# A change to a kernel

A Trainium2 kernel in Tile for eight cores. Each change is traced through the code before it is run; then its result is given, and at the end why.

## The inputs

From the reference program:

~~~python
kernel_name = 'mk_adaln_d2_jaxref_r8_fe2360'
~~~

The reference program's inputs, by name, type and shape, before any split over the cores:

~~~text
L0_attn_x: bfloat16 [8, 512, 128]
L0_attn_w_qkv: bfloat16 [384, 128]
L0_attn_w_proj: bfloat16 [128, 128]
L0_attn_b_proj: bfloat16 [128]
L0_ffn_gamma: bfloat16 [128]
L0_ffn_beta: bfloat16 [128]
L0_ffn_Wg: bfloat16 [8, 128]
L0_ffn_W1: bfloat16 [8, 128, 512]
L0_ffn_b1: bfloat16 [8, 512]
L0_ffn_W2: bfloat16 [8, 512, 128]
L0_ffn_b2: bfloat16 [8, 128]
L0_c: bfloat16 [8, 128]
L0_wmod: bfloat16 [128, 768]
L1_attn_Wq: bfloat16 [128, 128]
L1_attn_bq: bfloat16 [128]
L1_attn_Wk: bfloat16 [128, 128]
L1_attn_bk: bfloat16 [128]
L1_attn_Wv: bfloat16 [128, 1024]
L1_attn_bv: bfloat16 [1024]
L1_attn_gamma: bfloat16 [128]
L1_attn_beta: bfloat16 [128]
L1_ffn_gate_w: bfloat16 [8, 128]
L1_ffn_expert_w: bfloat16 [8, 128, 128]
L1_c: bfloat16 [8, 128]
L1_wmod: bfloat16 [128, 768]
~~~

## The kernel

This version passes the check below. Parts that the changes do not touch are left out, as marked.

~~~python
import contextlib
import concourse.tile as tile
from concourse import mybir
import concourse.bass as bass
F32 = mybir.dt.float32
BF = mybir.dt.bfloat16
U32 = mybir.dt.uint32
I32 = mybir.dt.int32
A = mybir.AluOpType
AF = mybir.ActivationFunctionType
ET = mybir.EngineType
X = mybir.AxisListType.X
# ... lines 13 to 20 left out
def kernel(tc, ins, outs):
    nc = tc.nc
    V, S, G, T, Y = nc.vector, nc.scalar, nc.gpsimd, nc.tensor, nc.sync
    with contextlib.ExitStack() as st:
        sp = st.enter_context(tc.sbuf_pool(name="sb", bufs=1))
        def sb(shape, dt, name):
            return sp.tile(shape, dt, name=name)
        def after(first, then):
            tc.add_manual_dep(then.ins, first.ins.name, NoSync, reason="order")
        S.preload_act_table_set("natural_log_exp_and_others")
        xt = sb([128, 4, 128], BF, "xt")
        cc_ = sb([128, 2], BF, "cc_")
        wmod = sb([128, 2, 768], BF, "wmod")
        wqkv = sb([128, 3, 128], BF, "wqkv")
        wpr = sb([128, 128], BF, "wpr")
        W1 = sb([128, 8, 512], BF, "W1")
        W2 = sb([128, 8, 4, 128], BF, "W2")
        rows = sb([8, 2, 128], BF, "rows")
        b1r = sb([1, 4096], BF, "b1r")
        b2r = sb([8, 128], BF, "b2r")
        colb = sb([128, 6], BF, "colb")
        bvc = sb([128, 8], BF, "bvc")
        wq = sb([128, 3, 128], BF, "wq")
        wv = sb([128, 1024], BF, "wv")
        ew = sb([128, 8, 128], BF, "ew")
# ... lines 46 to 53 stand in the diff
        S.dma_start(out=W1[:, 0:4], in_=ins["L0_ffn_W1"][0:4].rearrange("e d f -> d e f"))
        Y.dma_start(out=rows[:, 0, :], in_=ins["L0_ffn_Wg"][:, :])
        Y.dma_start(out=b2r[:], in_=ins["L0_ffn_b2"][:, :])
        S.dma_start(out=W1[:, 4:8], in_=ins["L0_ffn_W1"][4:8].rearrange("e d f -> d e f"))
        Y.dma_start(out=cc_[:, 1:2], in_=ins["L1_c"].rearrange("a d -> d a"))
        Y.dma_start(out=wmod[:, 1, :], in_=ins["L1_wmod"][:, :])
        Y.dma_start(out=W2[:, 0:4], in_=ins["L0_ffn_W2"][0:4].rearrange("e (k p) d -> p e k d", p=128))
        Y.dma_start(out=wv[:], in_=ins["L1_attn_Wv"][:, :])
        Y.dma_start(out=W2[:, 4:8], in_=ins["L0_ffn_W2"][4:8].rearrange("e (k p) d -> p e k d", p=128))
        Y.dma_start(out=wq[:, 0, :], in_=ins["L1_attn_Wq"][:, :])
        Y.dma_start(out=wq[:, 1, :], in_=ins["L1_attn_Wk"][:, :])
        Y.dma_start(out=ew[:], in_=ins["L1_ffn_expert_w"].rearrange("e f h -> f e h"))
        Y.dma_start(out=rows[:, 1, :], in_=ins["L1_ffn_gate_w"][:, :])
        ident = sb([128, 128], BF, "ident")
        V.memset(ident[:], 0.0)
        G.affine_select(out=ident[:], in_=ident[:], pattern=[[-1, 128]], compare_op=A.not_equal, fill=1.0, base=0, channel_multiplier=1)
        for i, n in enumerate(["L0_ffn_gamma", "L0_ffn_beta"]):
# ... lines 71 to 74 left out
        G.affine_select(out=mk3, in_=mk3, pattern=[[-8, 16], [0, 8]], compare_op=A.is_ge, fill=0.0, base=0, channel_multiplier=1)
        G.affine_select(out=mk3, in_=mk3, pattern=[[8, 16], [0, 8]], compare_op=A.is_ge, fill=0.0, base=7, channel_multiplier=-1)
        col(4, "L0_attn_b_proj")
        e127 = sb([128, 1], F32, "e127")
        V.memset(e127[:], 0.0)
        G.affine_select(out=e127[:], in_=e127[:], pattern=[[0, 1]], compare_op=A.not_equal, fill=1.0, base=-127, channel_multiplier=1)
        eps = sb([128, 2], F32, "eps")
        V.memset(eps[:, 0:1], 1e-5)
        V.memset(eps[:, 1:2], 1e-6)
        mhalf = sb([128, 2], F32, "mhalf")
        V.memset(mhalf[:], -0.5)
        L127 = sb([128, 128], BF, "L127")
        V.memset(L127[:], 0.0)
# ... lines 88 to 95 stand in the diff
            return pp.tile([128, 512], dt, name="b1", tag="b1", bufs=2)
        silh = sb([128, 2, 2], BF, "silh")
# ... lines 98 to 104 stand in the diff
            V.tensor_scalar_max(sc[:, 0:1], cc_[:, l:l + 1], -80.0)
            S.activation(out=sc[:, 1:2], in_=sc[:, 0:1], func=AF.Exp, scale=-1.0)
            sd = sb([128, 2], F32, "sd%d" % l)
            V.tensor_scalar_add(sd[:, 0:1], sc[:, 1:2], 1.0)
            V.reciprocal(out=sd[:, 1:2], in_=sd[:, 0:1])
            sil = sb([128, 1], F32, "sil%d" % l)
            V.tensor_tensor(out=sil[:], in0=sd[:, 1:2], in1=cc_[:, l:l + 1], op=A.mult)
            V.tensor_copy(out=silh[:, l, 0:1], in_=sil[:])
            V.tensor_tensor(out=silh[:, l, 1:2], in0=sil[:], in1=silh[:, l, 0:1], op=A.subtract)
            mp = pp.tile([128, 6, 2], F32, name="mp", tag="b1", bufs=2)
            for j in range(6):
                T.matmul(mp[:, j, :], lhsT=wmod[:, l, j * 128:(j + 1) * 128], rhs=silh[:, l, :], start=True, stop=True)
            V.tensor_reduce(out=mod[l][:], in_=mp[:], axis=X, op=A.add)
            V.tensor_scalar_add(modp[l][:], mod[l][:, 1::3], 1.0)
            sg = sb([128, 2], F32, "sg%d" % l)
            V.tensor_scalar(out=sg[:], in0=mod[l][:, 2::3], scalar1=0.0, scalar2=2.0, op0=A.is_ge, op1=A.mult)
            mg = sb([128, 2], F32, "mg%d" % l)
            V.scalar_tensor_tensor(out=mg[:], in0=mod[l][:, 2::3], scalar=-1.0, in1=mod[l][:, 2::3], op0=A.mult, op1=A.max)
            V.tensor_scalar_max(mg[:], mg[:], 0.25)
            V.scalar_tensor_tensor(out=gg[l][:], in0=sg[:], scalar=-1.0, in1=mg[:], op0=A.add, op1=A.mult)
        def mod_rows(l):
            mb = sb([128, 3], BF, "mb%d" % l)
            c0 = 4 - 3 * l
            V.tensor_copy(out=mb[:, 0:1], in_=mod[l][:, c0:c0 + 1])
            V.tensor_copy(out=mb[:, 1:2], in_=mod[l][:, c0 - 1:c0])
            V.tensor_copy(out=mb[:, 2:3], in_=gg[l][:, 1 - l:2 - l])
            pr = psb()
            for i in range(3):
                T.matmul(pr[:, i * 128:(i + 1) * 128], lhsT=mb[:, i:i + 1].to_broadcast([128, 128]), rhs=ident[:], start=True, stop=True)
            V.tensor_scalar_add(rbb[l][:, 0, :], pr[:, 0:128], 1.0)
            S.copy(out=rbb[l][:, 1, :], in_=pr[:, 128:256])
            S.copy(out=rbg[l][:], in_=pr[:, 256:384])
        def stats(src, cs, nm):
            n = len(cs)
# ... lines 139 to 145 stand in the diff
            r = sb([128, n], F32, nm + "r")
            v = sb([128, n], F32, nm + "v")
            if pool:
                G.tensor_scalar(out=v[:], in0=mv[:, :, 1], scalar1=1e-5, scalar2=None, op0=A.add)
                G.tensor_tensor(out=r[:], in0=v[:], in1=mhalf[:, 0:n], op=A.pow)
            else:
# ... lines 152 to 165 stand in the diff
            T.transpose(out=pw[:, j * 128:(j + 1) * 128], in_=wqkv[:, j, :], identity=ident[:])
        V.tensor_copy(out=wT[:].rearrange("p a b -> p (a b)"), in_=pw[:, 0:384])
        hT = sb([128, 512], BF, "hT")
        pt = psb(BF)
        for c in range(4):
            T.transpose(out=pt[:, c * 128:(c + 1) * 128], in_=xh[:, c, :], identity=ident[:])
        V.tensor_scalar(out=hT[:], in0=pt[:], scalar1=modp[0][:, 0:1], scalar2=mod[0][:, 0:1], op0=A.mult, op1=A.add)
        def elu1(ps, name):
            e = sb([128, 512], BF, name + "e")
            S.activation(out=e[:], in_=ps[:], func=AF.Relu, scale=-1.0)
            e2 = sb([128, 512], BF, name + "e2")
            S.activation(out=e2[:], in_=e[:], func=AF.Exp, scale=-1.0)
            q = sb([128, 512], BF, name + "r")
            V.tensor_scalar_max(q[:], ps[:], 0.0)
            o = sb([128, 512], BF, name)
            V.tensor_tensor(out=o[:], in0=q[:], in1=e2[:], op=A.add)
            return o
        pk = pp.tile([128, 1024], F32, name="pk", tag="up", bufs=2)
        for c in range(4):
            T.matmul(pk[:, c * 128:(c + 1) * 128], lhsT=hT[:, c * 128:(c + 1) * 128], rhs=wT[:, 1, :], start=True, stop=True)
        for c in range(4):
            T.matmul(pk[:, 512 + c * 128:512 + (c + 1) * 128], lhsT=hT[:, c * 128:(c + 1) * 128], rhs=wT[:, 2, :], start=True, stop=True)
        pq = pp.tile([128, 1024], F32, name="pq", tag="up", bufs=2)
        T.matmul(pq[:, 0:512], lhsT=wT[:, 0, :], rhs=hT[:], start=True, stop=True)
# ... lines 190 to 192 left out
        S.copy(out=va[:, :, 0:128], in_=pk[:, 512:1024].rearrange("p (c d) -> p c d", c=4))
        pkv = psb()
        for c in range(4):
            T.matmul(pkv[:, 0:129], lhsT=kf[:, c * 128:(c + 1) * 128], rhs=va[:, c, :], start=(c == 0), stop=(c == 3))
        qf = elu1(pq[:, 0:512], "qf")
        kvs = sb([128, 2, 128], BF, "kvs")
        ks = sb([128, 1], F32, "ks")
# ... lines 200 to 205 stand in the diff
        T.transpose(out=pwp[:, 0:128], in_=wps[:], identity=ident[:])
        wpT = sb([128, 128], BF, "wpT")
        S.copy(out=wpT[:], in_=pwp[:, 0:128])
        bpd = sb([128, 128], BF, "bpd")
        bpc = sb([128, 1], F32, "bpc")
        V.tensor_tensor(out=bpc[:], in0=gg[0][:, 0:1], in1=colb[:, 4:5], op=A.mult)
        V.tensor_scalar(out=bpd[:], in0=ident[:], scalar1=bpc[:], scalar2=None, op0=A.mult)
        pnd = pp.tile([128, 1024], F32, name="pnd", tag="up", bufs=2)
        x1 = sb([128, 4, 128], F32, "x1")
# ... lines 215 to 217 left out
        T.matmul(pnd[:, 512:1024], lhsT=kvs[:, 1, :], rhs=qf[:], start=True, stop=True)
        T.matmul(pnd[:, 0:512], lhsT=kvs[:, 0, :], rhs=qf[:], start=True, stop=True)
        for hf in range(2):
            sl = slice(hf * 256, hf * 256 + 256)
            S.activation(out=z1[:, sl], in_=pnd[:, 512 + hf * 256:768 + hf * 256], func=AF.Ln, bias=eps[:, 1:2])
            S.activation(out=z[:, sl], in_=z1[:, sl], func=AF.Exp, scale=-1.0)
            V.tensor_tensor(out=oT[:, sl], in0=pnd[:, sl], in1=z[:, sl], op=A.mult)
            px = psb()
            for i in range(2):
                c = 2 * hf + i
# ... lines 228 to 281 stand in the diff
            if m is None:
                V.tensor_copy(out=dst[:], in_=p[:, 0:8])
                return
            t = sb([128, 8], BF, "gateT%d" % i)
            V.tensor_copy(out=t[:], in_=p[:, 0:8])
# ... lines 287 to 301 stand in the diff
        lg = sb([128, 4, 8], F32, "lg")
        V.tensor_copy(out=lg[:], in_=pl[:])
        m8 = sb([128, 4, 8], F32, "m8")
        i8 = sb([128, 4, 8], U32, "i8")
        for c in range(4):
            V.max(out=m8[:, c, :], in_=lg[:, c, :])
        m8d = sb([128, 4, 8], F32, "m8d")
        V.tensor_tensor(out=m8d[:], in0=m8[:], in1=m8[:, :, 0:1].to_broadcast([128, 4, 8]), op=A.subtract)
        th = sb([128, 4, 8], F32, "th")
# ... lines 311 to 323 stand in the diff
        ex = sb([128, 4, 8], F32, "ex")
        V.scalar_tensor_tensor(out=ex[:], in0=th[:], scalar=1.0, in1=td[:], op0=A.add, op1=A.mult)
        zz = sb([128, 4], F32, "zz")
        V.tensor_reduce(out=zz[:], in_=ex[:], axis=X, op=A.add)
        dn = sb([128, 4], F32, "dn")
        V.tensor_tensor(out=dn[:], in0=ex[:, :, 0], in1=ex[:, :, 1], op=A.add)
        V.scalar_tensor_tensor(out=dn[:], in0=zz[:], scalar=1e-9, in1=dn[:], op0=A.mult, op1=A.add)
        V.reciprocal(out=dn[:], in_=dn[:])
        g12 = sb([128, 4, 2], F32, "g12")
        V.tensor_tensor(out=g12[:], in0=ex[:, :, 0:2], in1=dn[:].unsqueeze(2).to_broadcast([128, 4, 2]), op=A.mult)
        gts = sb([128, 4, 8], F32, "gts")
        ga1 = sb([128, 4, 8], F32, "ga1")
        ga2 = sb([128, 4, 8], F32, "ga2")
        V.tensor_tensor(out=ga1[:], in0=oh1[:], in1=g12[:, :, 0:1].to_broadcast([128, 4, 8]), op=A.mult)
        V.tensor_tensor(out=ga2[:], in0=oh2[:], in1=g12[:, :, 1:2].to_broadcast([128, 4, 8]), op=A.mult)
# ... lines 339 to 375 stand in the diff
                T.transpose(out=pg[0:8, i * 128:(i + 1) * 128], in_=gtb[:, 2 * hf + i, :], identity=ident[:])
            V.tensor_copy(out=gT[:, hf * 256:hf * 256 + 256], in_=pg[0:8, 0:256])
            pb = psb()
            for i in range(2):
                c = 2 * hf + i
                T.matmul(pb[:, i * 128:(i + 1) * 128], lhsT=gT[:, c * 128:(c + 1) * 128], rhs=b2s[:], start=True, stop=True)
                V.tensor_tensor(out=acc[c][:], in0=pb[:, i * 128:(i + 1) * 128], in1=acc[c][:], op=A.add)
        up(0, 0)
        for e in range(1, 8):
            up(0, e)
            down(0, e - 1)
# ... lines 387 to 391 left out
        mod_rows(1)
        for i, n in ((2, "L1_attn_gamma"), (3, "L1_attn_beta"), (5, "L1_attn_bq")):
            col(i, n)
        M1 = fold_matrix(2, "M1")
        G.dma_start(out=bvc[:], in_=ins["L1_attn_bv"].rearrange("(d k) -> d k", k=8))
        w4 = sb([128, 128, 4], F32, "w4")
        wv3 = wv[:].rearrange("p (a b) -> p a b", b=8)
        G.tensor_tensor(out=w4[:], in0=wv3[:, :, 0:4], in1=wv3[:, :, 4:8], op=A.add)
        w2_ = sb([128, 128, 2], F32, "w2_")
        G.tensor_tensor(out=w2_[:], in0=w4[:, :, 0:2], in1=w4[:, :, 2:4], op=A.add)
        G.tensor_tensor(out=wq[:, 2, :], in0=w2_[:, :, 0], in1=w2_[:, :, 1], op=A.add)
        bvs = sb([128, 1], F32, "bvs")
        V.tensor_reduce(out=bvs[:], in_=bvc[:], axis=X, op=A.add)
        bqf = sb([128, 1], F32, "bqf")
        V.tensor_copy(out=bqf[:], in_=colb[:, 5:6])
        bd = sb([128, 3, 128], BF, "bd")
        V.tensor_scalar(out=bd[:, 0, :], in0=ident[:], scalar1=bqf[:], scalar2=None, op0=A.mult)
        V.memset(bd[:, 1, :], 0.0)
        V.tensor_scalar(out=bd[:, 2, :], in0=ident[:], scalar1=bvs[:], scalar2=None, op0=A.mult)
        pwq = psb()
        T.matmul(pwq[:, 0:384], lhsT=M1[:], rhs=wq[:].rearrange("p a b -> p (a b)"), start=True, stop=False)
        T.matmul(pwq[:, 0:384], lhsT=L127[:], rhs=bd[:].rearrange("p a b -> p (a b)"), start=False, stop=True)
        wqp = sb([128, 2, 8, 32], BF, "wqp")
        V.memset(wqp[:], 0.0)
        G.affine_select(out=wqp[:, 1, :, 16:17], in_=wqp[:, 1, :, 16:17], pattern=[[0, 8], [0, 1]], compare_op=A.not_equal, fill=1.0, base=-127, channel_multiplier=1)
        V.tensor_scalar(out=wqp[:, :, :, 0:16], in0=pwq[:, 0:256].rearrange("p (w h k) -> p w h k", w=2, h=8), scalar1=0.5, scalar2=None, op0=A.mult)
        wvf = sb([128, 128], BF, "wvf")
        S.copy(out=wvf[:], in_=pwq[:, 256:384])
        ews = sb([128, 8, 128], BF, "ews")
        V.tensor_scalar(out=ews[:], in0=ew[:], scalar1=gg[1][:, 1:2], scalar2=None, op0=A.mult)
        dgb = sb([128, 128], F32, "dgb")
        V.tensor_scalar(out=dgb[:], in0=ident[:], scalar1=gg[1][:, 1:2], scalar2=None, op0=A.mult)
        ewT = sb([128, 8, 128], BF, "ewT")
        for hh in range(2):
            p = psb(BF)
# ... lines 427 to 434 stand in the diff
        G.affine_select(out=hsel[:], in_=hsel[:], pattern=[[-128, 2], [32, 8]], compare_op=A.is_ge, fill=0.0, base=15, channel_multiplier=-1)
        rowm = sb([128, 4], F32, "rowm")
        V.memset(rowm[:], 0.0)
# ... lines 438 to 590 stand in the diff
                cc.wait_inc(cc.sems[c], 16, acquire=[every[c][:]])
                Y.dma_start(out=outs[0][:, c * 128:(c + 1) * 128, :].rearrange("r p d -> p r d"), in_=every[c][:])
~~~

## The check

Each version is built for the chip and then run in the instruction-level simulator with its race detector on. The run must end, and the outputs must be finite and agree with the reference within bounds. A version can fail by a data race, a semaphore race, a deadlock, NaN or inf, wrong values, a read of memory that it has not written, or a refusal by the build. The simulator fills memory that was never written with NaN and refuses most reads of bytes that still belong to an earlier tile. Tile gives a tile its slot at its first write; tiles of one tag take their slots in the order in which the code first writes them, while other ready work may be reordered; a deadlock over slots is found when the kernel is built.

## Change 1, to the kernel above

~~~diff
--- before.py
+++ after.py
@@ -46,8 +46,8 @@
         def col(i, n):
             G.dma_start(out=colb[:, i:i + 1], in_=ins[n].rearrange("(d a) -> d a", a=1))
         Y.dma_start(out=cc_[:, 0:1], in_=ins["L0_c"].rearrange("a d -> d a"))
-        Y.dma_start(out=xt[:], in_=ins["L0_attn_x"][0].rearrange("(c p) d -> p c d", p=128))
-        S.dma_start(out=wmod[:, 0, :], in_=ins["L0_wmod"][:, :])
+        S.dma_start(out=xt[:], in_=ins["L0_attn_x"][0].rearrange("(c p) d -> p c d", p=128))
+        Y.dma_start(out=wmod[:, 0, :], in_=ins["L0_wmod"][:, :])
         Y.dma_start(out=wqkv[:], in_=ins["L0_attn_w_qkv"].rearrange("(j p) d -> p j d", p=128))
         S.dma_start(out=wpr[:], in_=ins["L0_attn_w_proj"][:, :])
         Y.dma_start(out=b1r[:], in_=ins["L0_ffn_b1"].rearrange("(a e) f -> a (e f)", a=1))
@@ -88,8 +88,8 @@
         V.memset(L127[:, 127:128], 1.0)
         onesb = sb([128, 128], BF, "onesb")
         V.memset(onesb[:], 1.0)
-        iota8 = sb([128, 8], F32, "iota8")
-        G.iota(iota8[:], pattern=[[1, 8]], base=0, channel_multiplier=0, allow_small_or_imprecise_dtypes=True)
+        iota8 = sb([128, 8], U32, "iota8")
+        G.iota(iota8[:], pattern=[[1, 8]], base=0, channel_multiplier=0)
         ph = st.enter_context(contextlib.ExitStack())
         pp = ph.enter_context(tc.psum_pool(name="ps", bufs=1))
         def psb(dt=F32):
@@ -98,7 +98,7 @@
         mod = [sb([128, 6], F32, "mod%d" % l) for l in range(2)]
         modp = [sb([128, 2], F32, "modp%d" % l) for l in range(2)]
         gg = [sb([128, 2], F32, "gg%d" % l) for l in range(2)]
-        rbb = [sb([128, 2, 128], BF, "rbb%d" % l) for l in range(2)]
+        rbb = [sb([128, 2, 128], F32, "rbb%d" % l) for l in range(2)]
         rbg = [sb([128, 128], F32, "rbg%d" % l) for l in range(2)]
         def mod_layer(l):
             sc = sb([128, 2], F32, "sc%d" % l)
@@ -139,7 +139,8 @@
             s6 = sb([128, n, 6], F32, nm + "s")
             mv = sb([128, n, 2], F32, nm + "m")
             for i, c in enumerate(cs):
-                V.bn_stats(out=s6[:, i, :], in_=src[:, c, :])
+                V.bn_stats(out=s6[:, i, :], in_=src(c))
+            for i, c in enumerate(cs):
                 V.bn_aggr(out=mv[:, i, :], in_=s6[:, i, :])
             return mv
         def rstd(mv, n, nm, pool=False):
@@ -152,14 +153,12 @@
                 S.activation(out=v[:], in_=mv[:, :, 1], func=AF.Ln, bias=eps[:, 0:1])
                 S.activation(out=r[:], in_=v[:], func=AF.Exp, scale=-0.5)
             return r
-        def norm(dst, src, cs, mv, r, w=128):
-            for i, c in enumerate(cs):
-                V.tensor_scalar(out=dst[:, c, 0:w], in0=src[:, c, 0:w], scalar1=mv[:, i, 0:1], scalar2=r[:, i:i + 1], op0=A.subtract, op1=A.mult)
         mod_layer(0)
-        mv = stats(xt, range(4), "l0")
+        mv = stats(lambda c: xt[:, c, :], range(4), "l0")
         r = rstd(mv, 4, "l0")
         xh = sb([128, 4, 128], BF, "xh")
-        norm(xh, xt, range(4), mv, r)
+        for c in range(4):
+            mv_last = V.tensor_scalar(out=xh[:, c, :], in0=xt[:, c, :], scalar1=mv[:, c, 0:1], scalar2=r[:, c:c + 1], op0=A.subtract, op1=A.mult)
         wT = sb([128, 3, 128], BF, "wT")
         pw = psb(BF)
         for j in range(3):
@@ -200,6 +199,7 @@
         V.tensor_copy(out=ks[:], in_=pkv[:, 128:129])
         V.tensor_scalar(out=kvs[:, 1, :], in0=mask[:], scalar1=ks[:], scalar2=None, op0=A.mult)
         V.tensor_tensor(out=kvs[:, 0, :], in0=pkv[:, 0:128], in1=mask[:], op=A.mult)
+        mod_rows(0)
         wps = sb([128, 128], BF, "wps")
         V.tensor_scalar(out=wps[:], in0=wpr[:], scalar1=gg[0][:, 0:1], scalar2=None, op0=A.mult)
         pwp = psb(BF)
@@ -228,54 +228,50 @@
                 T.matmul(px[:, i * 128:(i + 1) * 128], lhsT=onesb[:], rhs=bpd[:], start=True, stop=False)
                 T.matmul(px[:, i * 128:(i + 1) * 128], lhsT=oT[:, c * 128:(c + 1) * 128], rhs=wpT[:], start=False, stop=True)
             V.tensor_tensor(out=x1[:, 2 * hf:2 * hf + 2, :], in0=px[:, 0:256].rearrange("p (c d) -> p c d", c=2), in1=xt[:, 2 * hf:2 * hf + 2, :], op=A.add)
-        mod_rows(0)
-        def adaln(x_, l, hf, nm, h, n, pool):
-            cs = (2 * hf, 2 * hf + 1)
-            mv = stats(x_, cs, nm + "a")
-            r = rstd(mv, 2, nm + "a", pool)
-            xh_ = sb([128, 4, 128], BF, nm + "xh")
-            norm(xh_, x_, cs, mv, r)
-            a, b = cs[0], cs[1] + 1
-            hm = sb([128, 2, 128], BF, nm + "hm")
-            V.tensor_tensor(out=hm[:], in0=xh_[:, a:b, :], in1=rbb[l][:, 0:1, :].to_broadcast([128, 2, 128]), op=A.mult)
-            V.tensor_tensor(out=h[:, a:b, :], in0=hm[:], in1=rbb[l][:, 1:2, :].to_broadcast([128, 2, 128]), op=A.add)
-            mv = stats(h, cs, nm + "b")
-            r = rstd(mv, 2, nm + "b", pool)
-            norm(n, h, cs, mv, r, w=127)
-        def toT(dst, src, hf, eng):
-            p = psb(BF)
-            for i in range(2):
-                T.transpose(out=p[:, i * 128:(i + 1) * 128], in_=src[:, 2 * hf + i, :], identity=ident[:])
-            if eng is S:
-                S.copy(out=dst[:, hf * 256:hf * 256 + 256], in_=p[:, 0:256])
-            else:
-                V.tensor_copy(out=dst[:, hf * 256:hf * 256 + 256], in_=p[:, 0:256])
+        M0_first = []
         def fold_matrix(i, nm):
             gc = sb([128, 2], F32, nm + "g")
-            V.tensor_copy(out=gc[:, 0:1], in_=colb[:, i:i + 1])
+            first = V.tensor_copy(out=gc[:, 0:1], in_=colb[:, i:i + 1])
             V.tensor_tensor(out=gc[:, 1:2], in0=gc[:, 0:1], in1=e127[:], op=A.mult)
             m = sb([128, 128], BF, nm)
             V.tensor_scalar(out=m[:], in0=ident[:], scalar1=gc[:, 0:1], scalar2=gc[:, 1:2], op0=A.mult, op1=A.subtract)
             V.tensor_copy(out=m[:, 127:128], in_=colb[:, i + 1:i + 2])
+            M0_first.append(first)
             return m
+        M0 = fold_matrix(0, "M0")
+        after(mv_last, M0_first[0])
+        W1f = sb([128, 8, 512], BF, "W1f")
+        for e in range(8):
+            p = pp.tile([128, 512], F32, name="pf", tag="y", bufs=2)
+            T.matmul(p[:], lhsT=M0[:], rhs=W1[:, e, :], start=True, stop=False)
+            T.matmul(p[:], lhsT=L127[0:1, :], rhs=b1r[:, e * 512:(e + 1) * 512], start=False, stop=True)
+            S.copy(out=W1f[:, e, :], in_=p[:])
+        def adaln(xv, l, cs, nm, h, n, pool):
+            k = len(cs)
+            mv = stats(xv, cs, nm + "a")
+            r = rstd(mv, k, nm + "a", pool)
+            t1 = sb([128, k, 128], F32, nm + "t")
+            for i, c in enumerate(cs):
+                V.scalar_tensor_tensor(out=t1[:, i, :], in0=xv(c), scalar=mv[:, i, 0:1], in1=rbb[l][:, 0, :], op0=A.subtract, op1=A.mult)
+            for i, c in enumerate(cs):
+                V.scalar_tensor_tensor(out=h[:, c, :], in0=t1[:, i, :], scalar=r[:, i:i + 1], in1=rbb[l][:, 1, :], op0=A.mult, op1=A.add)
+            mv = stats(lambda c: h[:, c, :], cs, nm + "b")
+            r = rstd(mv, k, nm + "b", pool)
+            for i, c in enumerate(cs):
+                V.tensor_scalar(out=n[:, c, 0:127], in0=h[:, c, 0:127], scalar1=mv[:, i, 0:1], scalar2=r[:, i:i + 1], op0=A.subtract, op1=A.mult)
+        def toT(dst, src, cs):
+            p = psb(BF)
+            for i, c in enumerate(cs):
+                T.transpose(out=p[:, i * 128:(i + 1) * 128], in_=src[:, c, :], identity=ident[:])
+            V.tensor_copy(out=dst[:, cs[0] * 128:(cs[-1] + 1) * 128], in_=p[:, 0:128 * len(cs)])
         n0 = sb([128, 4, 128], BF, "n0")
         V.memset(n0[:, :, 127:128], 1.0)
         n1 = sb([128, 4, 128], BF, "n1")
         V.memset(n1[:, :, 127:128], 1.0)
-        h0 = sb([128, 4, 128], BF, "h0")
-        h1 = sb([128, 4, 128], BF, "h1")
+        h0 = sb([128, 4, 128], F32, "h0")
+        h1 = sb([128, 4, 128], F32, "h1")
         xnT = sb([128, 512], BF, "xnT")
         nT = sb([128, 512], BF, "nT")
-        M0 = fold_matrix(0, "M0")
-        W1f = sb([128, 8, 512], BF, "W1f")
-        def fold_W1(e, eng):
-            p = psb()
-            T.matmul(p[:], lhsT=M0[:], rhs=W1[:, e, :], start=True, stop=False)
-            T.matmul(p[:], lhsT=L127[0:1, :], rhs=b1r[:, e * 512:(e + 1) * 512], start=False, stop=True)
-            if eng is S:
-                S.copy(out=W1f[:, e, :], in_=p[:])
-            else:
-                V.tensor_copy(out=W1f[:, e, :], in_=p[:])
         def gate_T(i, dst, m=None):
             p = psb(BF)
             T.transpose(out=p[:, 0:8], in_=rows[:, i, :], identity=ident[0:8, 0:8])
@@ -287,15 +283,13 @@
             p2 = psb()
             T.matmul(p2[:, 0:8], lhsT=m[:], rhs=t[:], start=True, stop=True)
             V.tensor_copy(out=dst[:], in_=p2[:, 0:8])
-        fold_W1(0, S)
-        adaln(x1, 0, 0, "f0", h0, n0, False)
-        toT(xnT, n0, 0, V)
+        x1v = lambda c: x1[:, c, :]
+        adaln(x1v, 0, (0, 1), "f0", h0, n0, False)
+        toT(xnT, n0, (0, 1))
+        adaln(x1v, 0, (2, 3), "f1", h0, n0, False)
+        toT(xnT, n0, (2, 3))
         WgT = sb([128, 8], BF, "WgT")
         gate_T(0, WgT, M0)
-        for e in range(1, 8):
-            fold_W1(e, S if e % 2 else V)
-        adaln(x1, 0, 1, "f1", h0, n0, True)
-        toT(xnT, n0, 1, V)
         pl = pp.tile([128, 4, 8], F32, name="pl", tag="b1", bufs=2)
         for c in range(4):
             T.matmul(pl[:, c, :], lhsT=xnT[:, c * 128:(c + 1) * 128], rhs=WgT[:], start=True, stop=True)
@@ -311,13 +305,11 @@
         S.activation(out=th[:], in_=m8d[:], func=AF.Tanh, scale=0.5)
         for c in range(4):
             V.max_index(out=i8[:, c, :], in_max=m8[:, c, :], in_values=lg[:, c, :])
-        idf = sb([128, 4, 2], F32, "idf")
-        V.tensor_copy(out=idf[:], in_=i8[:, :, 0:2])
         oh1 = sb([128, 4, 8], F32, "oh1")
         oh2 = sb([128, 4, 8], F32, "oh2")
         iob = iota8[:].unsqueeze(1).to_broadcast([128, 4, 8])
-        V.tensor_tensor(out=oh1[:], in0=iob, in1=idf[:, :, 0:1].to_broadcast([128, 4, 8]), op=A.is_equal)
-        V.tensor_tensor(out=oh2[:], in0=iob, in1=idf[:, :, 1:2].to_broadcast([128, 4, 8]), op=A.is_equal)
+        V.tensor_tensor(out=oh1[:], in0=iob, in1=i8[:, :, 0:1].to_broadcast([128, 4, 8]), op=A.is_equal)
+        V.tensor_tensor(out=oh2[:], in0=iob, in1=i8[:, :, 1:2].to_broadcast([128, 4, 8]), op=A.is_equal)
         td = sb([128, 4, 8], F32, "td")
         V.tensor_scalar(out=td[:], in0=th[:], scalar1=-1.0, scalar2=1.0, op0=A.mult, op1=A.add)
         V.reciprocal(out=td[:], in_=td[:])
@@ -339,37 +331,48 @@
         V.tensor_tensor(out=gts[:], in0=ga1[:], in1=ga2[:], op=A.add)
         gtb = sb([128, 4, 8], BF, "gtb")
         V.tensor_copy(out=gtb[:], in_=gts[:])
-        for e in range(8):
-            G.tensor_tensor(out=W2[:, e], in0=W2[:, e], in1=rbg[0][:].unsqueeze(1).to_broadcast([128, 4, 128]), op=A.mult)
-        b2s = sb([8, 128], BF, "b2s")
-        V.tensor_tensor(out=b2s[:], in0=b2r[:], in1=rbg[0][0:8, :], op=A.mult)
         acc = [sb([128, 128], F32, "acc%d" % c) for c in range(4)]
         hg = sb([128, 4, 128], F32, "hg")
-        for hf in range(2):
-            a = 2 * hf
+        def scaleW2(e):
+            G.tensor_tensor(out=W2[:, e], in0=W2[:, e], in1=rbg[0][:].unsqueeze(1).to_broadcast([128, 4, 128]), op=A.mult)
+        scaleW2(0)
+        scaleW2(1)
+        for a in (0, 2):
             G.tensor_tensor(out=hg[:, a:a + 2, :], in0=h0[:, a:a + 2, :], in1=rbg[0][:].unsqueeze(1).to_broadcast([128, 2, 128]), op=A.mult)
             for c in (a, a + 1):
                 G.tensor_tensor(out=acc[c][:], in0=hg[:, c, :], in1=x1[:, c, :], op=A.add)
+            if a == 0:
+                for e in range(2, 8):
+                    scaleW2(e)
+        b2s = sb([8, 128], BF, "b2s")
+        V.tensor_tensor(out=b2s[:], in0=b2r[:], in1=rbg[0][0:8, :], op=A.mult)
         gT = sb([8, 512], BF, "gT")
         hp = ph.enter_context(tc.sbuf_pool(name="hid", bufs=3))
         hid = {}
         gelus = []
-        def up(hf, e):
-            t = hp.tile([128, 4, 256], BF, name="hidt")
-            p = pp.tile([128, 4, 256], F32, name="pu", tag="up", bufs=2)
-            for k in range(4):
-                T.matmul(p[:, k, :], lhsT=W1f[:, e, k * 128:(k + 1) * 128], rhs=xnT[:, hf * 256:hf * 256 + 256], start=True, stop=True)
+        def up(k, e):
+            t = hp.tile([128, 8, 128], BF, name="hidt")
+            p = pp.tile([128, 8, 128], F32, name="pu", tag="up", bufs=2)
+            if k == 0:
+                for q in range(4):
+                    T.matmul(p[:, 2 * q:2 * q + 2, :].rearrange("p a b -> p (a b)"), lhsT=W1f[:, e, q * 128:(q + 1) * 128], rhs=xnT[:, 0:256], start=True, stop=True)
+            else:
+                for q in range(8):
+                    T.matmul(p[:, q, :], lhsT=W1f[:, 2 * e + q // 4, (q % 4) * 128:(q % 4) * 128 + 128], rhs=xnT[:, (k + 1) * 128:(k + 2) * 128], start=True, stop=True)
             gelus.append(S.activation(out=t[:], in_=p[:], func=AF.Gelu_apprx_tanh))
-            hid[hf, e] = t
-        def down(hf, e):
-            t = hid[hf, e]
+            hid[k, e] = t
+        def down(k, e):
+            t = hid[k, e]
             p = pp.tile([128, 2, 128], F32, name="py", tag="y", bufs=2)
             for i in range(2):
-                for k in range(4):
-                    T.matmul(p[:, i, :], lhsT=t[:, k, i * 128:(i + 1) * 128], rhs=W2[:, e, k, :], start=(k == 0), stop=(k == 3))
+                for q in range(4):
+                    if k == 0:
+                        T.matmul(p[:, i, :], lhsT=t[:, 2 * q + i, :], rhs=W2[:, e, q, :], start=(q == 0), stop=(q == 3))
+                    else:
+                        T.matmul(p[:, i, :], lhsT=t[:, 4 * i + q, :], rhs=W2[:, 2 * e + i, q, :], start=(q == 0), stop=(q == 3))
             for i in range(2):
-                c = 2 * hf + i
-                V.scalar_tensor_tensor(out=acc[c][:], in0=p[:, i, :], scalar=gts[:, c, e:e + 1], in1=acc[c][:], op0=A.mult, op1=A.add)
+                c, x = (i, e) if k == 0 else (k + 1, 2 * e + i)
+                V.scalar_tensor_tensor(out=acc[c][:], in0=p[:, i, :], scalar=gts[:, c, x:x + 1], in1=acc[c][:], op0=A.mult, op1=A.add)
         def b2_add(hf):
             pg = psb(BF)
             for i in range(2):
@@ -427,8 +430,18 @@
             for e in range(4):
                 T.transpose(out=p[:, e * 128:(e + 1) * 128], in_=ews[:, hh * 4 + e, :], identity=ident[:])
             V.tensor_tensor(out=ewT[:, hh * 4:hh * 4 + 4, :], in0=p[:].rearrange("p (a b) -> p a b", a=4), in1=dgb[:].unsqueeze(1).to_broadcast([128, 4, 128]), op=A.add)
+        M1b = sb([128, 128], BF, "M1b")
+        mbe = sb([128, 1], F32, "mbe")
+        V.tensor_tensor(out=mbe[:], in0=modp[1][:, 1:2], in1=e127[:], op=A.mult)
+        V.tensor_scalar(out=M1b[:], in0=ident[:], scalar1=modp[1][:, 1:2], scalar2=mbe[:], op0=A.mult, op1=A.subtract)
+        V.tensor_copy(out=M1b[:, 127:128], in_=mod[1][:, 3:4])
+        ewf = sb([128, 8, 128], BF, "ewf")
+        for hh in range(2):
+            p = psb()
+            T.matmul(p[:], lhsT=M1b[:], rhs=ewT[:, hh * 4:hh * 4 + 4, :].rearrange("p a b -> p (a b)"), start=True, stop=True)
+            V.tensor_copy(out=ewf[:, hh * 4:hh * 4 + 4, :].rearrange("p a b -> p (a b)"), in_=p[:])
         gwT = sb([128, 8], BF, "gwT")
-        gate_T(1, gwT)
+        gate_T(1, gwT, M1b)
         hsel = sb([128, 2, 8], BF, "hsel")
         V.memset(hsel[:], 1.0)
         G.affine_select(out=hsel[:], in_=hsel[:], pattern=[[128, 2], [-32, 8]], compare_op=A.is_ge, fill=0.0, base=0, channel_multiplier=1)
@@ -438,153 +451,186 @@
         G.affine_select(out=rowm[:], in_=rowm[:], pattern=[[-32, 4]], compare_op=A.not_equal, fill=1.0, base=-16, channel_multiplier=1)
         rowc = sb([128, 1], F32, "rowc")
         V.tensor_reduce(out=rowc[:], in_=rowm[:], axis=X, op=A.add)
+        PIECES = ((0, 1), (2,), (3,))
+        BOUND = 40.0
         qq = sb([128, 2, 512], BF, "qq")
         kk = sb([128, 2, 512], BF, "kk")
         sqr = sb([128, 4, 512], BF, "sqr")
         vp = sb([128, 4, 8, 17], BF, "vp")
         V.memset(vp[:, :, :, 16:17], 1.0)
-        nrm = [sb([8, 2], F32, "nrm%d" % i) for i in range(2)]
         qsh = sb([128, 1], F32, "qsh")
-        def qkv(hf):
-            sl = slice(hf * 256, hf * 256 + 256)
+        ind = sb([128, 34], BF, "ind")
+        V.memset(ind[:], 0.0)
+        def qkv(k):
+            cs = PIECES[k]
+            n = 128 * len(cs)
+            lo = 128 * cs[0]
+            sl = slice(lo, lo + n)
             pqk = {}
             for w in (1, 0):
                 p = psb()
                 for g in range(2):
-                    T.matmul(p[:, g * 256:(g + 1) * 256], lhsT=wqp[:, w, 4 * g:4 * g + 4, :].rearrange("p a b -> p (a b)"), rhs=nT[:, sl], start=True, stop=True)
+                    T.matmul(p[:, g * n:(g + 1) * n], lhsT=wqp[:, w, 4 * g:4 * g + 4, :].rearrange("p a b -> p (a b)"), rhs=nT[:, sl], start=True, stop=True)
                 pqk[w] = p
-                S.activation(out=sqr[:, 2 * w:2 * w + 2, sl], in_=p[:].rearrange("p (g s) -> p g s", g=2), func=AF.Square)
                 if w == 1:
-                    V.tensor_copy(out=kk[:, :, sl], in_=p[:].rearrange("p (g s) -> p g s", g=2))
-            pn = pp.tile([8, 2, 256], F32, name="pn", tag="y", bufs=2)
-            for w in range(2):
-                for g in range(2):
-                    T.matmul(pn[:, w, :], lhsT=hsel[:, g, :], rhs=sqr[:, 2 * w + g, sl], start=(g == 0), stop=(g == 1))
-            if hf == 0:
-                bound(pn, 0)
-            for g in range(2):
-                V.tensor_scalar(out=qq[:, g, :].rearrange("p (b a) -> p b a", b=8)[:, :, 32 * hf:32 * hf + 32], in0=pqk[0][:, g * 256:(g + 1) * 256].rearrange("p (a b) -> p b a", b=8), scalar1=qsh[:], scalar2=None, op0=A.add)
-            if hf == 1:
-                bound(pn, 1)
+                    V.tensor_copy(out=kk[:, :, sl], in_=p[:, 0:2 * n].rearrange("p (g s) -> p g s", g=2))
+                elif k > 0:
+                    shifted_q(k, p)
+                S.activation(out=sqr[:, 2 * w:2 * w + 2, sl], in_=p[:, 0:2 * n].rearrange("p (g s) -> p g s", g=2), func=AF.Square)
+            if k == 0:
+                pn = pp.tile([8, 2, 256], F32, name="pn", tag="y", bufs=2)
+                for w in range(2):
+                    for g in range(2):
+                        T.matmul(pn[:, w, :], lhsT=hsel[:, g, :], rhs=sqr[:, 2 * w + g, sl], start=(g == 0), stop=(g == 1))
+                shift(pn)
+                shifted_q(0, pqk[0])
+            else:
+                pn = pp.tile([128, 2, 8], F32, name="pn", tag="y", bufs=2)
+                for w in range(2):
+                    for g in range(2):
+                        T.matmul(pn[:, w, :], lhsT=sqr[:, 2 * w + g, sl], rhs=hsel[:, g, :], start=(g == 0), stop=(g == 1))
+                V.tensor_scalar(out=ind[:, 16 * k - 14:16 * k + 2], in0=pn[:].rearrange("p a b -> p (a b)"), scalar1=BOUND, scalar2=None, op0=A.is_gt)
             pv = psb()
-            for i in range(2):
-                c = 2 * hf + i
+            for i, c in enumerate(cs):
                 T.matmul(pv[:, i * 128:(i + 1) * 128], lhsT=nT[:, c * 128:(c + 1) * 128], rhs=wvf[:], start=True, stop=True)
-            S.copy(out=vp[:, 2 * hf:2 * hf + 2, :, 0:16], in_=pv[:, 0:256].rearrange("p (c h k) -> p c h k", c=2, h=8))
-        def bound(pn, hf):
-            V.tensor_reduce(out=nrm[hf][:], in_=pn[:], axis=X, op=A.max)
-            if hf == 0:
-                nb = sb([8, 1], BF, "nb")
-                V.tensor_scalar(out=nb[:], in0=nrm[0][:, 0:1], scalar1=nrm[0][:, 1:2], scalar2=0.51, op0=A.add, op1=A.mult)
-                pb = psb()
-                T.matmul(pb[:, 0:8], lhsT=nb[:].to_broadcast([8, 128]), rhs=ident[0:8, 0:8], start=True, stop=True)
-                ngm = sb([128, 1], F32, "ngm")
-                V.tensor_reduce(out=ngm[:], in_=pb[:, 0:8], axis=X, op=A.max, negate=True)
-                V.tensor_tensor(out=qsh[:], in0=ngm[:], in1=rowc[:], op=A.mult)
-        x2v = [acc[c] for c in range(4)]
-        class _View:
-            def __getitem__(self, k):
-                return x2v[k[1]][:, k[2]]
-        x2 = _View()
+            S.copy(out=vp[:, cs[0]:cs[-1] + 1, :, 0:16], in_=pv[:, 0:n].rearrange("p (c h k) -> p c h k", c=len(cs), h=8))
+        def shifted_q(k, p):
+            lo, m = 16 * PIECES[k][0], 16 * len(PIECES[k])
+            V.tensor_scalar(out=qq[:].rearrange("p g (b a) -> p g b a", b=8)[:, :, :, lo:lo + m], in0=p[:, 0:16 * m].rearrange("p (g a b) -> p g b a", g=2, b=8), scalar1=qsh[:], scalar2=None, op0=A.add)
+        def shift(pn):
+            nrm = sb([8, 2], F32, "nrm")
+            V.tensor_reduce(out=nrm[:], in_=pn[:], axis=X, op=A.max)
+            V.tensor_scalar(out=ind[0:8, 0:2], in0=nrm[:], scalar1=BOUND, scalar2=None, op0=A.is_gt)
+            nb = sb([8, 1], BF, "nb")
+            V.tensor_scalar(out=nb[:], in0=nrm[:, 0:1], scalar1=nrm[:, 1:2], scalar2=0.51, op0=A.add, op1=A.mult)
+            pb = psb()
+            T.matmul(pb[:, 0:8], lhsT=nb[:].to_broadcast([8, 128]), rhs=ident[0:8, 0:8], start=True, stop=True)
+            ngm = sb([128, 1], F32, "ngm")
+            V.tensor_reduce(out=ngm[:], in_=pb[:, 0:8], axis=X, op=A.max, negate=True)
+            V.tensor_tensor(out=qsh[:], in0=ngm[:], in1=rowc[:], op=A.mult)
+        x2v = lambda c: acc[c][:]
         up(1, 0)
         down(0, 7)
         up(1, 1)
         down(1, 0)
-        adaln(x2, 1, 0, "g0", h1, n1, True)
-        toT(nT, n1, 0, V)
-        for e in range(2, 5):
-            up(1, e)
-            down(1, e - 1)
+        adaln(x2v, 1, PIECES[0], "g0", h1, n1, True)
+        up(1, 2)
+        down(1, 1)
+        up(1, 3)
+        down(1, 2)
+        toT(nT, n1, PIECES[0])
+        up(2, 0)
+        down(1, 3)
+        up(2, 1)
+        down(2, 0)
+        adaln(x2v, 1, PIECES[1], "g1", h1, n1, True)
         qkv(0)
-        for e in range(5, 8):
-            up(1, e)
-            down(1, e - 1)
+        up(2, 2)
+        down(2, 1)
+        up(2, 3)
+        down(2, 2)
         tl = S.preload_act_table_set("natural_log_exp_and_others")
         after(gelus[-1], tl)
-        down(1, 7)
-        adaln(x2, 1, 1, "g1", h1, n1, False)
-        toT(nT, n1, 1, V)
+        down(2, 3)
+        adaln(x2v, 1, PIECES[2], "g2", h1, n1, False)
+        toT(nT, n1, PIECES[1])
         qkv(1)
-        ph.close()
+        toT(nT, n1, PIECES[2])
+        qkv(2)
         res = [sb([128, 128], BF, "res%d" % c) for c in range(4)]
         every = [sb([128, 8, 128], BF, "every%d" % c) for c in range(4)]
-        P = [[sb([128, 8, 2, 64], BF, "P%d%d" % (c, t)) for t in range(4)] for c in range(4)]
-        with tc.psum_pool(name="ps2", bufs=1, reuse_waits="tile") as pp, tc.sbuf_pool(name="pr", bufs=3) as prp:
-            def probs(c, t, lo, hi):
-                g = c // 2
-                n = hi - lo
-                ps = pp.tile([128, 2, 512], F32, name="sc", tag="sc", bufs=2)
+        P = [sb([128, 4, 2, 8, 64], BF, "P%d" % c) for c in range(4)]
+        x3n = [sb([128, 128], BF, "x3n%d" % c) for c in range(4)]
+        for c in range(4):
+            V.memset(x3n[c][:, 127:128], 1.0)
+        prp = ph.enter_context(tc.sbuf_pool(name="pr", bufs=2))
+        def probs(c, ts, lo, hi):
+            g = c // 2
+            n = hi - lo
+            w = 512 if n > 32 else 8 * n
+            ps = pp.tile([128, 1024], F32, name="sc", tag="up", bufs=2)
+            k = 0
+            for t in ts:
                 for i in range(2):
                     j = 32 * ((2 * c + i) % 4)
-                    T.matmul(ps[:, i, 0:8 * n], lhsT=kk[j:j + 32, g, t * 128:(t + 1) * 128], rhs=qq[j:j + 32, g, :].rearrange("p (b a) -> p b a", b=8)[:, :, lo:hi], start=True, stop=True, tile_position=(j, 0))
-                return S.activation(out=P[c][t][:].rearrange("p b i a -> p i b a")[:, :, :, lo:hi], in_=ps[:, :, 0:8 * n].rearrange("p i (b a) -> p i b a", b=8), func=AF.Exp)
-            first = None
-            for c in range(4):
-                for t in range(2):
-                    x = probs(c, t, 0, 32)
-                    if first is None:
-                        first = x
-            after(tl, first)
-            for c in range(4):
-                for t in range(2):
-                    probs(c, t, 32, 64)
-                for t in range(2, 4):
-                    probs(c, t, 0, 64)
-                po = pp.tile([128, 8, 2, 17], F32, name="po", tag="po", bufs=2)
-                for t in range(4):
-                    for sr in range(8):
-                        T.matmul(po[:, sr].rearrange("p a b -> p (a b)"), lhsT=P[c][t][:, sr].rearrange("p i a -> p (i a)"), rhs=vp[:, t, 2 * c:2 * c + 2, :].rearrange("p a b -> p (a b)"), start=(t == 0 and sr == 0), stop=(t == 3 and sr == 7), skip_group_check=True)
-                rc = prp.tile([128, 8], F32, name="rc")
-                at = prp.tile([128, 128], F32, name="at")
-                for i in range(2):
-                    r = slice(64 * i, 64 * i + 64)
-                    V.reciprocal(out=rc[r], in_=po[r, :, i, 16])
-                for i in range(2):
-                    r = slice(64 * i, 64 * i + 64)
-                    V.tensor_tensor(out=at[r].rearrange("p (a b) -> p a b", a=8), in0=po[r, :, i, 0:16], in1=rc[r].unsqueeze(2).to_broadcast([64, 8, 16]), op=A.mult)
-                ag = prp.tile([128, 128], F32, name="ag")
-                V.tensor_tensor(out=ag[:], in0=at[:], in1=rbg[1][:], op=A.mult)
-                x3 = prp.tile([128, 128], F32, name="x3")
-                V.tensor_tensor(out=x3[:], in0=ag[:], in1=x2v[c][:], op=A.add)
-                s6 = prp.tile([128, 6], F32, name="s6")
-                V.bn_stats(out=s6[:], in_=x3[:])
-                mv = prp.tile([128, 2], F32, name="mv")
-                V.bn_aggr(out=mv[:], in_=s6[:])
-                rr = prp.tile([128, 2], F32, name="rr")
-                S.activation(out=rr[:, 0:1], in_=mv[:, 1:2], func=AF.Ln, bias=eps[:, 0:1])
-                S.activation(out=rr[:, 1:2], in_=rr[:, 0:1], func=AF.Exp, scale=-0.5)
-                x3n = prp.tile([128, 128], BF, name="x3n")
-                V.tensor_scalar(out=x3n[:], in0=x3[:], scalar1=mv[:, 0:1], scalar2=rr[:, 1:2], op0=A.subtract, op1=A.mult)
-                pT = pp.tile([128, 128], BF, name="pT", tag="tl", bufs=2)
-                T.transpose(out=pT[:], in_=x3n[:], identity=ident[:])
-                h2 = prp.tile([128, 128], BF, name="h2")
-                V.tensor_scalar(out=h2[:], in0=pT[:], scalar1=modp[1][:, 1:2], scalar2=mod[1][:, 3:4], op0=A.mult, op1=A.add)
-                pgt = pp.tile([128, 8], F32, name="pgt", tag="tl", bufs=2)
-                T.matmul(pgt[:], lhsT=h2[:], rhs=gwT[:], start=True, stop=True)
-                py = []
-                for i in range(2):
-                    pyi = pp.tile([128, 512], F32, name="py", tag="tl", bufs=2)
-                    T.matmul(pyi[:], lhsT=h2[:], rhs=ewT[:, 4 * i:4 * i + 4, :].rearrange("p a b -> p (a b)"), start=True, stop=True)
-                    py.append(pyi)
-                gs = prp.tile([128, 8], F32, name="gs")
-                V.tensor_copy(out=gs[:], in_=pgt[:])
-                gm = prp.tile([128, 8], F32, name="gm")
-                V.max(out=gm[:], in_=gs[:])
-                gi = prp.tile([128, 8], U32, name="gi")
-                V.max_index(out=gi[:], in_max=gm[:], in_values=gs[:])
-                gf = prp.tile([128, 1], F32, name="gf")
-                V.tensor_copy(out=gf[:], in_=gi[:, 0:1])
-                oh = prp.tile([128, 8], F32, name="oh")
-                V.tensor_scalar(out=oh[:], in0=iota8[:], scalar1=gf[:], scalar2=None, op0=A.is_equal)
-                ch = [prp.tile([128, 128], F32, name="ch%d" % i) for i in range(2)]
-                for e in range(8):
-                    yv = py[e // 4][:, (e % 4) * 128:(e % 4) * 128 + 128]
-                    i = e % 2
-                    if e == 1:
-                        V.tensor_scalar(out=ch[1][:], in0=yv, scalar1=oh[:, e:e + 1], scalar2=None, op0=A.mult)
-                    else:
-                        V.scalar_tensor_tensor(out=ch[i][:], in0=yv, scalar=oh[:, e:e + 1], in1=x3[:] if e == 0 else ch[i][:], op0=A.mult, op1=A.add)
-                V.tensor_tensor(out=res[c][:], in0=ch[0][:], in1=ch[1][:], op=A.add)
+                    T.matmul(ps[:, k * w:k * w + 8 * n], lhsT=kk[j:j + 32, g, t * 128:(t + 1) * 128], rhs=qq[j:j + 32, g, :].rearrange("p (b a) -> p b a", b=8)[:, :, lo:hi], start=True, stop=True, tile_position=(j, 0))
+                    k += 1
+            src = ps[:, 0:k * w].rearrange("p (k b) -> p k b", k=k)[:, :, 0:8 * n].rearrange("p k (b a) -> p k b a", a=n)
+            dst = P[c][:, ts[0]:ts[-1] + 1].rearrange("p t i b a -> p (t i) b a")[:, :, :, lo:hi]
+            return S.activation(out=dst, in_=src, func=AF.Exp)
+        def first_probs():
+            return [probs(c, (0, 1), 0, 32) for c in range(4)]
+        after(tl, first_probs()[0])
+        pfl = psb()
+        T.matmul(pfl[0:1, 0:34], lhsT=onesb[:, 0:1], rhs=ind[:], start=True, stop=True)
+        fl = sb([1, 1], I32, "fl")
+        V.tensor_reduce(out=fl[:], in_=pfl[0:1, 0:34], axis=X, op=A.max)
+        rv = nc.values_load(fl[:], engines=[ET.PE, ET.DVE, ET.Activation], min_val=0, max_val=128)
+        with tc.If(rv != 0):
+            for g in range(2):
+                for b in range(4):
+                    bs = slice(b * 128, b * 128 + 128)
+                    mp4 = prp.tile([128, 4, 32], BF, name="mp4")
+                    V.memset(mp4[:], 0.0)
+                    for jj in range(2):
+                        ps = pp.tile([128, 2, 512], F32, name="scm", tag="up", bufs=2)
+                        for i in range(2):
+                            j = 32 * (2 * jj + i)
+                            T.matmul(ps[:, i, :], lhsT=qq[j:j + 32, g, bs], rhs=kk[j:j + 32, g, :], start=True, stop=True, tile_position=(j, 0))
+                        V.tensor_reduce(out=mp4[:, 2 * jj:2 * jj + 2, 16:17].rearrange("p a b -> p (a b)"), in_=ps[:], axis=X, op=A.max, negate=True)
+                    pm = psb()
+                    T.matmul(pm[:, 0:128], lhsT=mp4[:].rearrange("p a b -> p (a b)"), rhs=ident[:], start=True, stop=True)
+                    V.tensor_tensor(out=qq[:, g, bs], in0=pm[:, 0:128], in1=qq[:, g, bs], op=A.add)
+            first_probs()
+        for c in range(4):
+            probs(c, (0, 1), 32, 48)
+            probs(c, (2,), 0, 48)
+            probs(c, (0, 1, 2), 48, 64)
+            probs(c, (3,), 0, 64)
+            po = pp.tile([128, 8, 17], F32, name="po", tag="b1", bufs=2)
+            for t in range(4):
+                for sr in range(8):
+                    for i in range(2):
+                        T.matmul(po[64 * i:64 * i + 64, sr, :], lhsT=P[c][:, t, i, sr, :], rhs=vp[:, t, 2 * c + i, :], start=(t == 0 and sr == 0), stop=(t == 3 and sr == 7), skip_group_check=True, tile_position=(0, 64 * i))
+            rc = prp.tile([128, 8], F32, name="rc")
+            V.reciprocal(out=rc[:], in_=po[:, :, 16])
+            at = prp.tile([128, 128], F32, name="at")
+            V.tensor_tensor(out=at[:].rearrange("p (a b) -> p a b", a=8), in0=po[:, :, 0:16], in1=rc[:].unsqueeze(2).to_broadcast([128, 8, 16]), op=A.mult)
+            ag = prp.tile([128, 128], F32, name="ag")
+            (G if c < 3 else V).tensor_tensor(out=ag[:], in0=at[:], in1=rbg[1][:], op=A.mult)
+            x3 = prp.tile([128, 128], F32, name="x3")
+            V.tensor_tensor(out=x3[:], in0=ag[:], in1=acc[c][:], op=A.add)
+            mv = stats(lambda c: x3[:], (c,), "o%d" % c)
+            r = rstd(mv, 1, "o%d" % c)
+            V.tensor_scalar(out=x3n[c][:, 0:127], in0=x3[:, 0:127], scalar1=mv[:, 0, 0:1], scalar2=r[:], op0=A.subtract, op1=A.mult)
+            pT = psb(BF)
+            T.transpose(out=pT[:, 0:128], in_=x3n[c][:], identity=ident[:])
+            xT = prp.tile([128, 128], BF, name="xT")
+            V.tensor_copy(out=xT[:], in_=pT[:, 0:128])
+            pgt = psb()
+            T.matmul(pgt[:, 0:8], lhsT=xT[:], rhs=gwT[:], start=True, stop=True)
+            py = []
+            for i in range(2):
+                pyi = pp.tile([128, 512], F32, name="py", tag="y", bufs=2)
+                T.matmul(pyi[:], lhsT=xT[:], rhs=ewf[:, 4 * i:4 * i + 4, :].rearrange("p a b -> p (a b)"), start=True, stop=True)
+                py.append(pyi)
+            gs = prp.tile([128, 8], F32, name="gs")
+            V.tensor_copy(out=gs[:], in_=pgt[:, 0:8])
+            gm = prp.tile([128, 8], F32, name="gm")
+            V.max(out=gm[:], in_=gs[:])
+            gi = prp.tile([128, 8], U32, name="gi")
+            V.max_index(out=gi[:], in_max=gm[:], in_values=gs[:])
+            oh = prp.tile([128, 8], F32, name="oh")
+            V.tensor_tensor(out=oh[:], in0=iota8[:], in1=gi[:, 0:1].to_broadcast([128, 8]), op=A.is_equal)
+            ch = [prp.tile([128, 128], F32, name="ch%d" % i) for i in range(2)]
+            for e in range(8):
+                yv = py[e // 4][:, (e % 4) * 128:(e % 4) * 128 + 128]
+                i = e % 2
+                if e == 1:
+                    V.tensor_scalar(out=ch[1][:], in0=yv, scalar1=oh[:, e:e + 1], scalar2=None, op0=A.mult)
+                else:
+                    V.scalar_tensor_tensor(out=ch[i][:], in0=yv, scalar=oh[:, e:e + 1], in1=x3[:] if e == 0 else ch[i][:], op0=A.mult, op1=A.add)
+            V.tensor_tensor(out=res[c][:], in0=ch[0][:], in1=ch[1][:], op=A.add)
         with tc.collective(replica_groups=[list(range(8))], shared_outs=[e[:] for e in every], sems=4) as cc:
             for c in range(4):
                 cc.remote_dma_broadcast_einops(every[c][:], res[c][:], remote_sem=cc.sems[c], repeat="R p f -> S p R f")
~~~

### Trace

1. Diff in order.
   - xt and wmod loads swap queues.
   - iota8 becomes U32.
   - rbb becomes F32.
   - stats takes a callable, and norm is inlined.
   - mod_rows(0) moves up, before wps.
   - M0 and the W1 fold move up and use PSUM tag "y"; adaln and toT take chunk lists; h0 and h1 become F32.
   - Both f-pieces of adaln run before WgT; the idf copy goes.
   - W2 scaling is interleaved; up/down use [128,8,128] tiles with k = 0, 1, 2.
   - M1b and ewf are added.
   - qkv runs in three pieces, with ind, shift and shifted_q.
   - P becomes one tile per c; pool ps2 goes; probs packs several blocks into one "up" tile; an If fallback is added; po uses column tiles.

2. Queues and iota. xt and wmod keep their names and destinations, so Tile orders their readers. Both is_equal inputs are now U32 (iota8 with i8, iota8 with gi) holding 0 to 7, and these values are exact in the VectorE's fp32 arithmetic. No finding here.

3. adaln arithmetic. t1 = (x − mean)·rbb[:,0], then h = t1·r + rbb[:,1]. mod_rows writes 1+scale into row 0 and shift into row 1, so the formula holds. Does rbb[0] exist before it is read? mod_rows(0) now precedes it. n columns 0 to 126 are written by adaln, and column 127 by `V.memset(n0[:, :, 127:128], 1.0)` and its twin for n1.

4. PSUM space. "b1" has 2 one-bank slots, "up" 2 two-bank slots and "y" 2 one-bank slots: 2+4+2 = 8 banks. ps2 no longer exists, so the total is exactly full and fits.

5. up/down. For k=0, q=0 writes p[:,0:2] and q=3 writes p[:,6:8]: 1 KiB each, two per bank. down reads t[:, 2q+i], which is hidden block q, token chunk i. For k=1, e=0, q=5 uses expert 1, hidden block 1, tokens 256:384; down reads t[:, 4i+q] with W2[:, 2e+i] and acc[2]. For k=2, e=3, the last pair is experts 6 and 7 into acc[3]. hid has 3 slots, and each up is followed by the previous down, so at most two are live. Is each acc complete before adaln? down(0,7) precedes g0, down(1,3) precedes g1, down(2,3) precedes g2. Calls to b2_add lie in lines left out.

6. qkv. k=0: n=256, two groups fill 512 columns; k=1: n=128, 256 columns. shifted_q(0): lo=0, m=32, p[:,0:512]; shifted_q(2): lo=48, m=16, p[:,0:256]. qsh is written by `shift(pn)` before shifted_q(0). In b1, pqk[1] and pqk[0] take both slots; pb reuses the slot of pqk[1], whose readers (the kk copy and Square) need nothing later. There is no slot cycle. ind columns 0:2, 2:18 and 18:34 fill 34, over a memset.

7. M1b. Row 127 is −modp[127] for j<127, and column 127 is the shift. x3n has 1 in column 127 from its memset, and normalized entries sum to zero, so the fold gives the same product. ewT is complete before ewf is made, and gate_T(1, gwT, M1b) uses the same fold.

8. probs, first call: c=0, ts=(0,1), lo=0, hi=32. n=32, so `w = 512 if n > 32 else 8 * n` gives 256.
   - k=0: t=0, i=0, j=0, columns 0:256, bytes 0:1024, first bank.
   - k=1: t=0, i=1, j=32, columns 256:512, bytes 1024:2048, the same first bank.
   - k=2 and k=3: t=1, rows 0 and 32, both in the second bank.

   Each matmul contracts 32 rows at `tile_position=(j, 0)` and writes all 128 output partitions. The removed code wrote `ps[:, i, 0:8 * n]`, so i=0 and i=1 were always in different banks.

9. Does anything order k=0 against k=1? Both are TensorE instructions, and nothing between them makes PE wait; the Exp that reads the tile comes after all four. The Trainium skill's PSUM page says different row tiles may not access the same bank at one time, that software must keep them apart, and that two TensorE writes from different row tiles of one tiling mode into one bank and quadrant raise PSUM_COLLISION at 4 or more fp32 columns. Its TensorE page describes such row-tiled matmuls as running concurrently, starting about 4 ns apart; in-order completion does not stop the overlap. Tile gives two TensorE instructions queue order only, which is stated not to suffice across row tiles. Disjoint columns do not help, since the rule is by bank. The suspicion stands.

10. Extent. (0,1),32,48 has n=16, w=128: four blocks, rows j and j+32, all in bank 0. (0,1,2),48,64 puts k=0 to 3 in bank 0 and k=4, 5 in bank 1. (2,),0,48 and (3,),0,64 have w=512 and keep i in separate banks. The fallback's `ps[:, i, :]` also separates them. The conflict therefore recurs for every c, on the path always taken.

11. po. i=0 writes partitions 0:64 and i=1 writes 64:128 of one bank with tile positions (0,0) and (0,64). These are column tiles over all 128 rows, which may share a bank on disjoint partitions. start at t=0, sr=0 clears quadrants 0–1 for i=0 and 2–3 for i=1; later sr blocks find clear bits and overwrite, then accumulate. This is sound.

12. The If. fl is at most 128, inside max_val. The body uses PE, VectorE and ScalarE, all in the engines list. mp4 is memset before its column 16 is used, and the PSUM tiles come from the same tags. Then po, pT and pgt share b1, and each is released by a VectorE read that needs no later b1 tile. po's blocks in P are all covered: t=0,1 over 0:32, 32:48, 48:64; t=2 over 0:48, 48:64; t=3 over 0:64.

13. Weighing. Values, slots and coverage trace correctly. The one fault is met at the first first_probs call on every schedule: two row tiles write one PSUM bank with no wait between them. The doubt is whether the check's detector models conflicts between two TensorE writes. The forecast is a PSUM bank conflict, reported as a data race.

Verdict before the run: it fails with a data race (chance of passing: 42 in 100).

### Result

The version failed with a data race.

~~~text
concourse.bass_interp.WorkerRaceCondition: Worker process crashed during simulation: 1 (exit code 1), 2 (exit code 1), 3 (exit code 1), 4 (exit code 1), 5 (exit code 1), 6 (exit code 1), 7 (exit code 1), 8 (exit code 1)
Worker 1 raised bass_rust.PsumBankConflict: PSUM bank conflict (core 0): PE WRITE(sc_1138) and the earlier PE WRITE(sc_1138) both use PSUM bank 4, partitions 0-31, and nothing orders them: the earlier instruction is PE instruction #672 and engine PE is only synchronized with PE instructions through #658. PSUM collision: two Tensor Engine matmuls from different row tiles (stationary operands at SBUF partitions 0 and 32, tiling mode 32x128) write the same PSUM bank quadrant (partitions 0-127 and 0-127) without ordering. The PE array runs different row tiles of one tiling mode concurrently; on tr [cut]
Prior Instruction I-1139 :  PE Matmult wait:S[DVE_88]>=229 out=[dt.float32@sc_1138_set:[[1024, 128], [1, 256]]] in=[dt.bfloat16@qq_775_set:[[1024, 32], [64, 8], [1, 32]], dt.bfloat16@kk_776_set:[[1024, 32], [1, 128]]] start_tensor_calc=True stop_tensor_calc=True tile_size=(32, 128) tile_position=(0, 0) ldweights=False  layer=timed_kernel
Current Instruction I-1140 :  PE Matmult out=[dt.float32@sc_1138_set+256:[[1024, 128], [1, 256]]] in=[dt.bfloat16@qq_775_set+32768:[[1024, 32], [64, 8], [1, 32]], dt.bfloat16@kk_776_set+32768:[[1024, 32], [1, 128]]] start_tensor_calc=True stop_tensor_calc=True tile_size=(32, 128) tile_position=(32, 0) ldweights=False  layer=timed_kernel
Prior Instruction Traceback:
File "kernel.py", line 563, in kernel
after(tl, first_probs()[0])
File "kernel.py", line 562, in first_probs
return [probs(c, (0, 1), 0, 32) for c in range(4)]
File "kernel.py", line 556, in probs
T.matmul(ps[:, k * w:k * w + 8 * n], lhsT=kk[j:j + 32, g, t * 
~~~

## Trying a fix

Steps 8 to 10 found it: I-1139 and I-1140 are k=0 and k=1 of `first_probs`, stationary partitions 0 and 32, both in bank 4 of sc_1138; PE is synchronized only through #658. Each row group needs its own bank, with P ordered to keep one Exp.

~~~diff
--- before.py
+++ after.py
@@ -540,5 +540,5 @@
         res = [sb([128, 128], BF, "res%d" % c) for c in range(4)]
         every = [sb([128, 8, 128], BF, "every%d" % c) for c in range(4)]
-        P = [sb([128, 4, 2, 8, 64], BF, "P%d" % c) for c in range(4)]
+        P = [sb([128, 2, 4, 8, 64], BF, "P%d" % c) for c in range(4)]
         x3n = [sb([128, 128], BF, "x3n%d" % c) for c in range(4)]
         for c in range(4):
@@ -548,14 +548,12 @@
             g = c // 2
             n = hi - lo
-            w = 512 if n > 32 else 8 * n
-            ps = pp.tile([128, 1024], F32, name="sc", tag="up", bufs=2)
-            k = 0
-            for t in ts:
+            w = 8 * n
+            ps = pp.tile([128, 2, 512], F32, name="sc", tag="up", bufs=2)
+            for k, t in enumerate(ts):
                 for i in range(2):
                     j = 32 * ((2 * c + i) % 4)
-                    T.matmul(ps[:, k * w:k * w + 8 * n], lhsT=kk[j:j + 32, g, t * 128:(t + 1) * 128], rhs=qq[j:j + 32, g, :].rearrange("p (b a) -> p b a", b=8)[:, :, lo:hi], start=True, stop=True, tile_position=(j, 0))
-                    k += 1
-            src = ps[:, 0:k * w].rearrange("p (k b) -> p k b", k=k)[:, :, 0:8 * n].rearrange("p k (b a) -> p k b a", a=n)
-            dst = P[c][:, ts[0]:ts[-1] + 1].rearrange("p t i b a -> p (t i) b a")[:, :, :, lo:hi]
+                    T.matmul(ps[:, i, k * w:(k + 1) * w], lhsT=kk[j:j + 32, g, t * 128:(t + 1) * 128], rhs=qq[j:j + 32, g, :].rearrange("p (b a) -> p b a", b=8)[:, :, lo:hi], start=True, stop=True, tile_position=(j, 0))
+            src = ps[:, :, 0:len(ts) * w].rearrange("p i (b a) -> p i b a", a=n)
+            dst = P[c][:, :, ts[0]:ts[-1] + 1].rearrange("p i t b a -> p i (t b) a")[:, :, :, lo:hi]
             return S.activation(out=dst, in_=src, func=AF.Exp)
         def first_probs():
@@ -592,5 +590,5 @@
                 for sr in range(8):
                     for i in range(2):
-                        T.matmul(po[64 * i:64 * i + 64, sr, :], lhsT=P[c][:, t, i, sr, :], rhs=vp[:, t, 2 * c + i, :], start=(t == 0 and sr == 0), stop=(t == 3 and sr == 7), skip_group_check=True, tile_position=(0, 64 * i))
+                        T.matmul(po[64 * i:64 * i + 64, sr, :], lhsT=P[c][:, i, t, sr, :], rhs=vp[:, t, 2 * c + i, :], start=(t == 0 and sr == 0), stop=(t == 3 and sr == 7), skip_group_check=True, tile_position=(0, 64 * i))
             rc = prp.tile([128, 8], F32, name="rc")
             V.reciprocal(out=rc[:], in_=po[:, :, 16])
~~~

In each call, bank i now takes only one row group. The calls fill 512, 256, 384, 384 and 512 columns per bank, so no block crosses one, and slot reuse waits for the Exp. P keeps its size; `(t b)` has one step of 64, so both Exp operands keep three free dimensions. Only `po` reads P and its index follows. The remaining risk is a later fault in the column tiles or the `If`, which the stop hid. Chance of passing: 80 in 100.

The patched version passed the check.

The run confirms that one row group per bank removes the conflict, and that the reordered `P`, the one Exp per call and the `po` reads give values within bounds in the simulator; the patched version was not run on a chip. It cures the fault and adds no wait. The packing stays, though the n=16 call on `(0, 1)` now spreads over two banks instead of one. Whether the check enters the `If` arm is not shown, and no hunk was tested alone.

## Why change 1 failed

Different row tiles may not access one PSUM bank at the same time, and software must order them: the Trainium skill's PSUM page states it. Queue order on TensorE is not such an order, and disjoint columns do not help.

Before the change `ps[:, i, 0:8 * n]` let i choose the bank, so the two row tiles never shared one.

The chip is expected to report the error too: the page measured error 1004 at 4 or more fp32 columns per matmul, for writes from different row tiles of one tiling mode into one bank and 32-partition quadrant, and here both writes are of one tiling mode and cover all four quadrants.

The trace in hindsight. Steps 8 and 9 decided it, with the bank arithmetic and the row-tile rule. Step 10 holds too.

Step 13's doubt, whether the detector models two TensorE writes, is settled: it does. Step 11's reading of `po` as column tiles has support, since the patched version keeps those tile positions and passes the check.

Step 5 left the calls of `b2_add` to lines left out. Step 12's claims on the `If` fallback stay open, because a passing run does not show that the arm was entered.

To carry over. When matmuls with different row `tile_position` values are repacked into one PSUM tile, compute the bank of each block: two row tiles of one tiling mode must not write the same bank and 32-partition quadrant unless something orders them, even in disjoint columns.
